# A change to a kernel

A Trainium2 kernel in raw Bass. Each change is traced through the code before it is run; then its result is given, and at the end why.

## The inputs

From the reference program:

~~~python
kernel_name = 'mk_flamingo_gated_d1_seqx_r4_59f3fa'
~~~

The reference program's inputs, by name, type and shape:

~~~text
x: float32 [4, 512, 512]
ctx_512: float32 [4, 512, 128]
g_xattn: float32 [1]
g_ffn: float32 [1]
L0_xattn_W_k: float32 [128, 128]
L0_xattn_b_k: float32 [128]
L0_xattn_ln_gamma: float32 [512]
L0_xattn_ln_beta: float32 [512]
L0_ffn_gate_w: float32 [512, 32]
L0_ffn_e_bias: float32 [32]
L0_ffn_Wu: float32 [32, 512, 256]
L0_ffn_Wd: float32 [32, 256, 512]
L0_ffn_Wsu: float32 [512, 1024]
L0_ffn_Wsd: float32 [1024, 512]
~~~

## The kernel

This version passes the check below. Parts that the changes do not touch are left out, as marked.

~~~python
from contextlib import ExitStack
import concourse.bass as bass
from concourse import mybir
P = 128
N_BATCH, SEQ, H = 4, 512, 512
DC = 128
TPB = SEQ // P
NT = N_BATCH * TPB
HB = H // P
E, INNER = 32, 256
IB = INNER // P
SI = 1024
SB = SI // P
TOPK, GROUPS, TOP_GROUPS, SCALE = 4, 4, 2, 2.5
EG = E // GROUPS
UNROLL = 4
N_TILES = -(-((NT * P * TOPK + E * (P - 1)) // P) // UNROLL) * UNROLL
W_SLOTS = 4
FAR = -1.0e30
def block_kernel(nc, x, ctx_in, g_xattn, g_ffn, w_k, b_k, ln_gamma, ln_beta,
                 gate_w, e_bias, w_up, w_down, w_sh_up, w_sh_down, out):
    f32, i32, u32 = mybir.dt.float32, mybir.dt.int32, mybir.dt.uint32
    f16, bf16 = mybir.dt.float16, mybir.dt.bfloat16
    ALU, ACT, AX = mybir.AluOpType, mybir.ActivationFunctionType, mybir.AxisListType
    ds = bass.ds
    with ExitStack() as stack:
        def sb(name, shape, dt=f32):
            return stack.enter_context(nc.sbuf_tensor(name, shape, dt))
        def bank(name):
            return stack.enter_context(nc.psum_tensor(name, [P, 512], f32))
        def sem(name):
            return stack.enter_context(nc.semaphore(name))
        h_dram = nc.dram_tensor("h_rows", (NT * P, H), f32).ap()
        y_dram = nc.dram_tensor("y_rows", (N_TILES * P, H), f32).ap()
        X = sb("X", [P, NT, H])
        X2 = X[:, :, :].rearrange("p t n -> p (t n)")
        HR = sb("HR", [P, TPB, H])
        hT = sb("hT", [P, HB, SEQ])
        wk = sb("wk", [P, DC])
        wkT = sb("wkT", [P, DC])
# ... lines 41 to 50 left out
        LG = sb("LG", [P, NT, E])
# ... lines 52 to 57 left out
        esum = sb("esum", [P, TPB])
        ecoef = sb("ecoef", [P, TPB])
        ident = sb("ident", [P, P])
        mhalf = sb("mhalf", [P, TPB])
        lower = sb("lower", [P, P], bf16)
        ones = sb("ones", [P, P], bf16)
        zeros = sb("zeros", [P, P], f16)
        iota_i = sb("iota_i", [P, P], i32)
        iota_f = sb("iota_f", [P, P])
        iota_h = sb("iota_h", [P, P], f16)
        part_i = sb("part_i", [P, 1], i32)
        part_f = sb("part_f", [P, 1])
        tok_i = sb("tok_i", [P, NT], i32)
        tok_f = sb("tok_f", [P, NT])
        lt44 = sb("lt44", [P, GROUPS, GROUPS])
        edge = sb("edge", [P, NT])
        w4 = sb("w4", [P, NT * TOPK])
        wsum = sb("wsum", [P, NT])
        n_tl = sb("n_tl", [P, E])
        tend = sb("tend", [P, E])
        base = sb("base", [P, E])
        onesE = sb("onesE", [P, E])
        s4i = sb("s4i", [P, NT * TOPK], u32)
        eid = sb("eid", [P, 4])
        eid_i = sb("eid_i", [P, 2], i32)
        tab = sb("tab", [1, 2 * P], i32)
        used_tab = sb("used_tab", [1, 2], i32)
        done_tab = sb("done_tab", [1, E], i32)
        idx_g = sb("idx_g", [P, N_TILES], u32)
        idx_now = sb("idx_now", [P, UNROLL], u32)
        yidx = sb("yidx", [P, UNROLL * TOPK], u32)
        gate_v = sb("gate_v", [P, 1])
        gate_p = sb("gate_p", [1, 2 * UNROLL + 2])
        with ExitStack() as early:
            def at(name, shape, where=early, dt=f32):
                return where.enter_context(nc.sbuf_tensor(name, shape, dt))
            wu = at("wu", [P, W_SLOTS, HB, INNER])
            wd = at("wd", [P, W_SLOTS, IB, H])
            with ExitStack() as attention:
# ... lines 97 to 100 left out
                PS = at("PS", [P, TPB, SEQ], attention)
# ... lines 102 to 108 left out
            with ExitStack() as route:
                sc = at("sc", [P, NT, E], route)
                sfc = at("sfc", [P, NT, E], route)
                sm = at("sm", [P, NT, E], route)
                gsm = at("gsm", [P, 6, NT * GROUPS], route)
                gcmp = at("gcmp", [P, 2, NT, GROUPS, GROUPS], route)
                top8 = at("top8", [P, NT, 8], route)
                idx8 = at("idx8", [P, NT, 8], route, u32)
                idxf = at("idxf", [P, NT, TOPK], route)
                chosen = at("chosen", [P, NT, E], route, bf16)
                pre = at("pre", [P, NT + 1, E], route)
                s4 = at("s4", [P, NT * TOPK], route)
                sp_i = at("sp_i", [P, 2, NT * TOPK], route, u32)
                sp_f = at("sp_f", [P, 2, NT * TOPK], route)
                with ExitStack() as choice:
                    tmp = at("tmp", [P, NT, TOPK, E], choice)
                    oneh = at("oneh", [P, NT, TOPK, E], choice)
                selA = at("selA", [P, NT, TOPK, P], route, f16)
                selB = at("selB", [P, NT, TOPK, N_TILES], route, f16)
            xg = at("xg", [P, UNROLL, H])
            xgT = at("xgT", [P, 2, HB, P])
            erel = at("erel", [P, 2, INNER])
            eact = at("eact", [P, 2, INNER])
            eactT = at("eactT", [P, 2, IB, P])
            yb = at("yb", [P, UNROLL, H])
        selA2 = selA[:, :, :, :].rearrange("p t k n -> p (t k n)")
        selB2 = selB[:, :, :, :].rearrange("p t k n -> p (t k n)")
        wu2 = wu[:, :, :, :].rearrange("p s h n -> p (s h n)")
        wd2 = wd[:, :, :, :].rearrange("p s h n -> p (s h n)")
        yg = sb("yg", [P, UNROLL, TOPK, H])
        T = [bank("T0"), bank("T1")]
        U = [bank("U0"), bank("U1")]
        D = [bank("D0"), bank("D1"), bank("D2"), bank("D3")]
        names = """d_fill d_small d_x d_ctx d_w d_h d_out
            pool_c pool_r pool_idx pool_cidx pool_sel
            dve_v dve_p dve_kv dve_pT dve_z dve_e dve_x1 dve_h dve_act dve_sh dve_hT dve_lg dve_ch
            dve_M dve_tab dve_sel dve_tabT dve_idx dve_eact dve_eT dve_y dve_cmb
            act_c act_ctxT act_kvT act_pT act_outT act_sim act_e act_r act_hT act_lgT act_sq act_sc act_xT act_er
            pe_wk pe_ctxT pe_kvT pe_kv pe_pT pe_outT pe_sim pe_up pe_down pe_hT pe_lgT pe_lg pe_rank
            pe_tab pe_ix pe_xT pe_eu pe_eT pe_ed
            sp_w""".split()
        s = {n: sem(n) for n in names}
        d_wt = [sem(f"d_wt{i}") for i in range(W_SLOTS)]
        d_xg = [sem(f"d_xg{i}") for i in range(UNROLL)]
        d_y = [sem(f"d_y{i}") for i in range(UNROLL)]
        d_yg = [sem(f"d_yg{i}") for i in range(UNROLL)]
        def wait(eng, name, n):
            eng.wait_ge(s[name], n)
        def wait_first(eng, name, n):
            eng.wait_ge(s["pool_c"], 1)
            eng.wait_ge(s[name], n)
        def load_used(eng):
            wait(eng, "dve_tab", 3)
            return eng.value_load(used_tab[0:1, 0:1], min_val=NT * TOPK, max_val=N_TILES)
        def gate_pool(pool, sem_, n, at=0):
            pool.wait_ge(sem_, n)
            pool.tensor_tensor(gate_p[:, at:at + 1], mhalf[0:1, 0:1], mhalf[0:1, 0:1], ALU.add)
        blk = stack.enter_context(nc.Block())
        @blk.sync
        def _(sp):
            small = [(wk[:, :], w_k), (bk[:, :], b_k.rearrange("(p a) -> p a", a=1)),
                     (gam[:, :], ln_gamma.rearrange("(a n) -> a n", a=1).broadcast_to([P, SEQ])),
                     (bet[:, :], ln_beta.rearrange("(a n) -> a n", a=1).broadcast_to([P, SEQ])),
                     (g_raw[:, 0:1], g_xattn.rearrange("(a n) -> a n", a=1).broadcast_to([P, 1])),
                     (g_raw[:, 1:2], g_ffn.rearrange("(a n) -> a n", a=1).broadcast_to([P, 1])),
                     (ebias[:, :], e_bias.rearrange("(a n) -> a n", a=1).broadcast_to([P, E])),
                     (gate[:, :, :], gate_w.rearrange("(h p) e -> p h e", p=P))]
            x_rows = x.rearrange("b (t p) n -> p (b t) n", p=P)
            ctx_rows = ctx_in.rearrange("b (t p) n -> p (b t) n", p=P)
            h_rows = h_dram.rearrange("(t p) n -> p t n", p=P)
            sp.dma_start(X[:, 0:TPB, :], x_rows[:, 0:TPB, :]).then_inc(s["d_x"], 16)
            sp.dma_start(ctx_b[:, :, :], ctx_rows[:, 0:TPB, :]).then_inc(s["d_ctx"], 16)
            for dst, src in small:
                sp.dma_start(dst, src).then_inc(s["d_small"], 16)
            sp.dma_start(wsu[:, :, :], w_sh_up.rearrange("(h p) n -> p h n", p=P)).then_inc(s["d_w"], 16)
            sp.dma_start(wsd[:, :, :], w_sh_down.rearrange("(k p) n -> p k n", p=P)).then_inc(s["d_w"], 16)
            with sp.Fori(1, N_BATCH) as b:
                wait(sp, "d_x", 16 * b)
                sp.dma_start(X[:, ds(TPB * b, TPB), :], x_rows[:, ds(TPB * b, TPB), :]).then_inc(s["d_x"], 16)
                wait(sp, "pe_ctxT", b)
                sp.dma_start(ctx_b[:, :, :], ctx_rows[:, ds(TPB * b, TPB), :]).then_inc(s["d_ctx"], 16)
                wait(sp, "dve_h", TPB * b)
                sp.dma_start(h_rows[:, ds(TPB * b - TPB, TPB), :], HR[:, :, :]).then_inc(s["d_h"], 16)
            wait(sp, "dve_h", NT)
            sp.dma_start(h_rows[:, NT - TPB:NT, :], HR[:, :, :]).then_inc(s["d_h"], 16)
            wu_rows = w_up.rearrange("e (h p) n -> p (e h) n", p=P)
            wd_rows = w_down.rearrange("e (k p) n -> p (e k) n", p=P)
            def load(e, slot):
                sp.dma_start(wu[:, slot, :, :], wu_rows[:, ds(e * HB, HB), :]).then_inc(d_wt[slot], 16)
                sp.dma_start(wd[:, slot, :, :], wd_rows[:, ds(e * IB, IB), :]).then_inc(d_wt[slot], 16)
            for e in range(W_SLOTS):
                load(e, e)
            for e in range(W_SLOTS - 1):
                sp.wait_ge(d_wt[e], 32)
                sp.sem_inc(s["sp_w"], 1)
            wait(sp, "dve_tab", 3)
            with sp.Fori(W_SLOTS, E - W_SLOTS + 1, W_SLOTS) as i:
                for j in range(W_SLOTS):
                    free_at = sp.value_load(done_tab[0:1, ds(i + (j - W_SLOTS), 1)], min_val=1, max_val=N_TILES + 1)
                    wait(sp, "pe_ed", free_at)
                    load(i + j, j)
                    before = (j - 1) % W_SLOTS
                    sp.wait_ge(d_wt[before], 8 * (i + (j - 1 - before)) + 32)
                    sp.sem_inc(s["sp_w"], 1)
            sp.wait_ge(d_wt[W_SLOTS - 1], 32 * (E // W_SLOTS))
            sp.sem_inc(s["sp_w"], 1)
            used = load_used(sp)
            y_groups = y_dram.rearrange("(t p) n -> p t n", p=P)
            with sp.Fori(NT * TOPK, N_TILES - UNROLL + 1, UNROLL) as i:
                with sp.If(i < used):
                    sp.sem_inc(s["d_fill"], 16)
                with sp.Else():
                    sp.dma_start(y_groups[:, ds(i, UNROLL), :], X[:, 0:UNROLL, :]).then_inc(s["d_fill"], 16)
            out_rows = out.rearrange("b (t p) n -> p (b t) n", p=P)
            with sp.Fori(0, NT) as t:
                wait(sp, "dve_cmb", TOPK * (t + 1))
                sp.dma_start(out_rows[:, ds(t, 1), :], X[:, ds(t, 1), :]).then_inc(s["d_out"], 16)
            wait(sp, "d_out", 16 * NT)
        @blk.gpsimd
        def _(pool):
            c = s["pool_c"]
            pool.memset(ident[:, :], 0.0).then_inc(c, 1)
            pool.memset(lower[:, :], 0.0).then_inc(c, 1)
            pool.memset(ones[:, :], 1.0).then_inc(c, 1)
            pool.memset(zeros[:, :], 0.0).then_inc(c, 1)
            pool.memset(mhalf[:, :], -0.5).then_inc(c, 1)
            pool.memset(lt44[:, :, :], 0.0).then_inc(c, 1)
            pool.memset(onesE[:, :], 1.0).then_inc(c, 1)
            pool.iota(iota_i[:, :], pattern=[[1, P]], base=0, channel_multiplier=0).then_inc(c, 1)
            pool.iota(part_i[:, :], pattern=[[0, 1]], base=0, channel_multiplier=1).then_inc(c, 1)
            pool.iota(tok_i[:, :], pattern=[[P, NT]], base=0, channel_multiplier=1).then_inc(c, 1)
            wait(pool, "pool_c", 10)
            pool.affine_select(out=ident[:, :], in_=ident[:, :], compare_op=ALU.not_equal, fill=1.0,
                               base=0, pattern=[[-1, P]], channel_multiplier=1).then_inc(c, 1)
            pool.affine_select(out=lower[:, :], in_=lower[:, :], compare_op=ALU.is_ge, fill=1.0,
                               base=0, pattern=[[-1, P]], channel_multiplier=1).then_inc(c, 1)
            pool.affine_select(out=lt44[:, :, :], in_=lt44[:, :, :], compare_op=ALU.is_ge, fill=1.0,
                               base=0, pattern=[[-1, GROUPS], [1, GROUPS]], channel_multiplier=0).then_inc(c, 1)
            pool.tensor_copy(iota_f[:, :], iota_i[:, :]).then_inc(c, 1)
            pool.tensor_copy(iota_h[:, :], iota_i[:, :]).then_inc(c, 1)
            pool.tensor_copy(part_f[:, :], part_i[:, :]).then_inc(c, 1)
            pool.tensor_copy(tok_f[:, :], tok_i[:, :]).then_inc(c, 1)
            pool.tensor_scalar(edge[:, :], iota_i[:, 0:NT], float(P), 0.0, ALU.mult, ALU.add).then_inc(c, 1)
            with pool.Fori(0, N_BATCH) as b:
                for j in range(3):
                    wait(pool, "dve_v", 3 * b + j + 1)
                    pool.tensor_tensor(rstd[:, j, :], veps[:, :], mhalf[:, :], ALU.pow).then_inc(s["pool_r"], 1)
            wait(pool, "dve_sel", 1)
            tk = selB[:, :, :, :].rearrange("p t k n -> p t (k n)")
            pool.tensor_tensor(tk, tk, tok_f[:, :].unsqueeze(2).broadcast_to([P, NT, TOPK * N_TILES]),
                               ALU.mult).then_inc(s["pool_sel"], 1)
            wait(pool, "dve_idx", 1)
            wait(pool, "d_h", 16 * N_BATCH)
            def gather(i, u, first):
                if not first:
                    wait_first(pool, "pe_xT", i + (u - UNROLL + 1))
                pool.tensor_copy(idx_now[:, u:u + 1], idx_g[:, ds(i + u, 1)]).then_inc(s["pool_idx"], 1)
                gate_pool(pool, s["pool_idx"], i + u + 1)
                pool.indirect_dma_start(out=xg[:, u, :], out_offset=None, in_=h_dram[:, :],
                                        in_offset=bass.IndirectOffsetOnAxis(ap=idx_now[:, u:u + 1], axis=0),
                                        bounds_check=NT * P - 1).then_inc(d_xg[u], 16)
            used = load_used(pool)
            for u in range(UNROLL):
                gather(0, u, True)
            with pool.Fori(UNROLL, N_TILES - UNROLL + 1, UNROLL) as i:
                with pool.If(i < used):
                    for u in range(UNROLL):
                        gather(i, u, False)
            stored = pool.value_load(used_tab[0:1, 1:2], min_val=16, max_val=16 * N_TILES // UNROLL)
            wait(pool, "d_fill", 16 * (N_TILES - NT * TOPK) // UNROLL)
            for u in range(UNROLL):
                gate_pool(pool, d_y[u], stored, 2 + u)
            def combine(t, first):
                for u in range(UNROLL):
                    if not first:
                        gate_pool(pool, s["dve_cmb"], TOPK * (t + (u + 1 - UNROLL)), 2 + UNROLL + u)
                    pool.tensor_copy(yidx[:, u * TOPK:(u + 1) * TOPK], s4i[:, ds((t + u) * TOPK, TOPK)])\
                        .then_inc(s["pool_cidx"], 1)
                    gate_pool(pool, s["pool_cidx"], t + u + 1, 1)
                    for k in range(TOPK):
                        at = u * TOPK + k
                        pool.indirect_dma_start(out=yg[:, u, k, :], out_offset=None, in_=y_dram[:, :],
                                                in_offset=bass.IndirectOffsetOnAxis(ap=yidx[:, at:at + 1], axis=0),
                                                bounds_check=N_TILES * P - 1).then_inc(d_yg[u], 16)
            combine(0, True)
            with pool.Fori(UNROLL, NT - UNROLL + 1, UNROLL) as t:
                combine(t, False)
        @blk.scalar
        def _(ac):
            def go(out_, in_, func, name, **kw):
                return ac.activation(out_, in_, func, **kw).then_inc(s[name], 1)
            wait(ac, "d_small", 16 * 8)
            go(g_tanh[:, :], g_raw[:, :], ACT.Tanh, "act_c")
            wait(ac, "pe_wk", 1)
            go(wkT[:, :], T[0][:, 0:DC], ACT.Copy, "act_c")
            def attend(b):
                wait(ac, "pe_ctxT", b + 1)
                go(ctxT[:, :], T[0][:, :], ACT.Copy, "act_ctxT")
                wait(ac, "pe_kvT", b + 1)
                go(kvT[:, :], U[0][:, :], ACT.Identity, "act_kvT", bias=bk[:, 0:1])
                for jb in (0, 2):
                    wait(ac, "pe_pT", TPB * b + jb + 1)
                    go(pT[:, jb, :], T[0][:, :], ACT.Copy, "act_pT")
                wait(ac, "pe_outT", b + 1)
                go(outT[:, :], U[1][:, :], ACT.Copy, "act_outT", scale=float(SEQ) ** -0.5)
                for it in range(TPB):
                    wait(ac, "pe_sim", TPB * b + it + 1)
                    go(PS[:, it, :], D[it][:, :], ACT.Copy, "act_sim")
            def relu(b, k):
                wait(ac, "pe_up", SB * b + k + 1)
                if k >= 2:
                    wait(ac, "dve_act", SB * b + k - 1)
                elif not (isinstance(b, int) and b == 0):
                    wait(ac, "dve_act", SB * b)
                go(rel[:, k % 2, :], U[k % 2][:, :], ACT.Relu, "act_r")
            def relu_last(k):
                b = N_BATCH - 1
                wait(ac, "pe_up", SB * b + k + 1)
                if k < 2:
                    wait(ac, "dve_act", SB * b)
                    wait(ac, "pe_down", SB * b)
                else:
                    wait(ac, "act_sq", k - 1)
                    wait(ac, "pe_down", SB * b + k - 1)
                go(rel[:, k % 2, :], U[k % 2][:, :], ACT.Relu, "act_r")
                wait(ac, "act_r", SB * b + k + 1)
                go(act[:, k % 2, :], rel[:, k % 2, :], ACT.Square, "act_sq")
            def exps(b, it):
                wait(ac, "dve_z", TPB * b + it + 1)
                if it >= 2:
                    wait(ac, "dve_x1", TPB * b + it - 1)
                elif not (isinstance(b, int) and b == 0):
                    wait(ac, "dve_x1", TPB * b + it - 1)
                go(ex[:, it % 2, :], t2[:, it % 2, :], ACT.Exp, "act_e",
                   bias=nmax[:, it:it + 1], accum_out=esum[:, it:it + 1])
            def ends(b):
                for it in (0, 2):
                    wait(ac, "pe_hT", TPB * b + it + 1)
                    go(hT[:, :, it * P:(it + 1) * P], T[0][:, :].rearrange("p (h n) -> p h n", h=HB),
                       ACT.Copy, "act_hT")
                wait(ac, "pe_lgT", b + 1)
                go(lgT[:, :], U[0][0:E, :], ACT.Copy, "act_lgT")
# ... lines 351 to 365 left out
            def tile_in(i, u):
                wait(ac, "pe_xT", i + u + 1)
                go(xgT[:, u % 2, :, :], T[u % 2][:, :].rearrange("p (h n) -> p h n", h=HB), ACT.Copy, "act_xT")
            def tile_relu(i, u):
                wait(ac, "pe_eu", i + u + 1)
                go(erel[:, u % 2, :], U[u % 2][:, 0:INNER], ACT.Relu, "act_er")
            def store(i, u):
                wait(ac, "dve_y", i + u + 1)
                ac.dma_start(y_dram[ds((i + u) * P, P), :], yb[:, u, :]).then_inc(d_y[u], 16)
            used = load_used(ac)
            tile_in(0, 0)
            tile_relu(0, 0)
            tile_in(0, 1)
            def tiles(i, final=False):
                for u in range(UNROLL):
                    if u + 2 < UNROLL:
                        tile_in(i, u + 2)
                    elif not final:
                        with ac.If(i + UNROLL < used):
                            tile_in(i, u + 2)
                    if u + 1 < UNROLL:
                        tile_relu(i, u + 1)
                    elif not final:
                        with ac.If(i + UNROLL < used):
                            tile_relu(i, u + 1)
                    store(i, u)
            with ac.Fori(0, N_TILES - 2 * UNROLL + 1, UNROLL) as i:
                with ac.If(i < used):
                    tiles(i)
            with ac.If(used > N_TILES - UNROLL):
                tiles(N_TILES - UNROLL, final=True)
        @blk.vector
        def _(ve):
            chain = [0]
            def link(ins):
                chain[0] += 1
                ins.then_inc(s["dve_ch"], 1)
                wait(ve, "dve_ch", chain[0])
            ve.memset(gate_v[:, :], 0.0).then_inc(s["dve_sh"], 1)
            wait(ve, "d_small", 16 * 8)
            wait(ve, "act_c", 1)
            STEPS = 40
            def batch(b, shared):
                first = isinstance(b, int) and b == 0
                n = [0]
                def step(ins):
                    n[0] += 1
                    ins.then_inc(s["dve_e"], 1)
                def settle(w=wait):
                    w(ve, "dve_e", STEPS * b + n[0])
                def Xt(it):
                    return X2[:, ds((TPB * b + it) * H, H)]
                def stats(src, eps, which):
                    for it in range(TPB):
                        step(ve.bn_stats(bst[:, it, :], src(it)))
                    settle()
                    ve.memset(gate_v[:, :], 0.0)
                    for it in range(TPB):
                        step(ve.bn_aggr(mv[:, it, :], bst[:, it, :]))
                    settle()
                    ve.tensor_scalar(veps[:, :], mv[:, :, 1], eps, None, ALU.add).then_inc(s["dve_v"], 1)
                    wait(ve, "pool_r", 3 * b + which + 1)
                wait_first(ve, "d_x", 16 * b + 16)
                stats(Xt, 1e-5, 0)
                for it in range(TPB):
                    ve.tensor_scalar(PS[:, it, :], Xt(it), mv[:, it, 0:1], rstd[:, 0, it:it + 1],
                                     ALU.subtract, ALU.mult).then_inc(s["dve_p"], 1)
                wait(ve, "pe_kv", b + 1)
                ve.tensor_copy(kv[:, :, :], T[1][:, :].rearrange("p (j d) -> p j d", d=DC)).then_inc(s["dve_kv"], 1)
# ... lines 435 to 439 left out
                for it in range(TPB):
# ... lines 441 to 450 left out
                    ve.tensor_reduce(nmax[:, it:it + 1], t2[:, it % 2, :], AX.X, ALU.max,
                                     negate=True).then_inc(s["dve_z"], 1)
                    if shared:
                        square(b - 1, 2 * it)
# ... lines 455 to 460 left out
                    ve.scalar_tensor_tensor(Xt(it), ex[:, it % 2, :], ecoef[:, it:it + 1], Xt(it),
                                            ALU.mult, ALU.add).then_inc(s["dve_x1"], 1)
                wait_first(ve, "dve_x1", TPB * b + TPB)
                stats(Xt, 1e-5, 2)
                if not first:
                    wait(ve, "d_h", 16 * b)
                for it in range(TPB):
                    ve.tensor_scalar(HR[:, it, :], Xt(it), mv[:, it, 0:1], rstd[:, 2, it:it + 1],
                                     ALU.subtract, ALU.mult).then_inc(s["dve_h"], 1)
                if shared:
                    add_shared(b - 1)
# ... lines 472 to 475 left out
                wait(ve, "pe_lg", b + 1)
                ve.tensor_copy(LG2[:, ds(b * (TPB * E), TPB * E)], U[1][:, 0:TPB * E]).then_inc(s["dve_lg"], 1)
                wait(ve, "dve_h", TPB * b + TPB)
                assert n[0] == STEPS, n
            def square(b, k):
                wait(ve, "act_r", SB * b + k + 1)
                if k >= 2:
                    wait(ve, "pe_down", SB * b + k - 1)
                elif not (isinstance(b, int) and b == 0):
                    wait(ve, "pe_down", SB * b)
                ve.scalar_tensor_tensor(act[:, k % 2, :], U[k % 2][:, :], 0.0, rel[:, k % 2, :],
                                        ALU.max, ALU.mult).then_inc(s["dve_act"], 1)
            def add_shared(b):
                wait(ve, "pe_down", SB * b + SB)
                for it in range(TPB):
                    xs = X2[:, ds((TPB * b + it) * H, H)]
                    ve.scalar_tensor_tensor(xs, D[it][:, :], g_tanh[:, 1:2], xs, ALU.mult, ALU.add)\
                      .then_inc(s["dve_sh"], 1)
            batch(0, False)
            with ve.Fori(1, N_BATCH) as b:
                batch(b, True)
            wait(ve, "act_sc", 1)
            link(ve.memset(pre[:, 0, :], 0.0))
            wait(ve, "pool_c", 18)
            grp = lambda t: t[:, :, :].rearrange("p t (g e) -> p (t g) e", e=EG)
            m1, cnt, m2, q, gs, gm = (gsm[:, j, :] for j in range(6))
            bc8 = lambda a: a.unsqueeze(2).broadcast_to([P, NT * GROUPS, EG])
            link(ve.tensor_tensor(sfc[:, :, :], sc[:, :, :], ebias[:, :].unsqueeze(1).broadcast_to([P, NT, E]), ALU.add))
            link(ve.tensor_reduce(m1, grp(sfc), AX.X, ALU.max))
            link(ve.tensor_tensor(grp(sm), grp(sfc), bc8(m1), ALU.is_equal))
            link(ve.tensor_reduce(cnt, grp(sm), AX.X, ALU.add))
            link(ve.scalar_tensor_tensor(sm[:, :, :], sm[:, :, :], FAR, sfc[:, :, :], ALU.mult, ALU.add))
            link(ve.tensor_reduce(m2, grp(sm), AX.X, ALU.max))
            link(ve.tensor_scalar(q, cnt, 2.0, FAR, ALU.is_lt, ALU.mult))
            link(ve.tensor_tensor(q, q, m1, ALU.add))
            link(ve.tensor_tensor(m2, m2, q, ALU.max))
            link(ve.tensor_tensor(gs, m1, m2, ALU.add))
            g3 = gs.rearrange("p (t g) -> p t g", g=GROUPS)
            other = g3.unsqueeze(2).broadcast_to([P, NT, GROUPS, GROUPS])
# ... lines 515 to 523 left out
            for t in range(NT):
                ve.max(top8[:, t, :], sm[:, t, :]).then_inc(s["dve_ch"], 1)
            chain[0] += NT
            wait(ve, "dve_ch", chain[0])
# ... lines 528 to 556 left out
            link(ve.tensor_tensor_scan(tend[:, :], onesE[:, :], n_tl[:, :], 0.0, ALU.mult, ALU.add))
            ve.tensor_copy(used_tab[0:1, 0:1], tend[0:1, E - 1:E]).then_inc(s["dve_tab"], 1)
            link(ve.tensor_scalar(eid[0:1, 2:3], tend[0:1, E - 1:E], float(UNROLL - 1), None, ALU.add))
            link(ve.tensor_copy(eid_i[0:1, 0:1], eid[0:1, 2:3]))
            link(ve.tensor_scalar(used_tab[0:1, 1:2], eid_i[0:1, 0:1], 2, 4, ALU.logical_shift_right,
                                  ALU.logical_shift_left))
            ve.tensor_scalar(done_tab[0:1, :], tend[0:1, :], 1.0, None, ALU.add).then_inc(s["dve_tab"], 1)
            link(ve.tensor_tensor(base[:, :], tend[:, :], n_tl[:, :], ALU.subtract))
            link(ve.tensor_scalar(base[:, :], base[:, :], float(P), None, ALU.mult))
# ... lines 566 to 573 left out
            link(ve.tensor_copy(eid[:, 1:2], eid_i[:, 1:2]))
            ve.tensor_scalar(eid[:, 0:1], eid[:, 0:1], 1.0, None, ALU.add).then_inc(s["dve_tabT"], 1)
            link(ve.tensor_tensor(tmp[:, :, :, :], oneh[:, :, :, :], byk(p16), ALU.mult))
            link(ve.tensor_reduce(s4[:, :], t3, AX.X, ALU.add))
# ... lines 578 to 581 left out
            ve.tensor_tensor(selB[:, :, :, :].rearrange("p t k n -> p (t k) n"),
                             iota_f[:, 0:N_TILES].unsqueeze(1).broadcast_to([P, NT * TOPK, N_TILES]),
                             sp_f[:, 1, :].unsqueeze(2).broadcast_to([P, NT * TOPK, N_TILES]),
                             ALU.is_equal).then_inc(s["dve_sel"], 1)
            ve.tensor_tensor(selA[:, :, :, :].rearrange("p t k n -> p (t k) n"),
                             iota_f[:, :].unsqueeze(1).broadcast_to([P, NT * TOPK, P]),
                             sp_f[:, 0, :].unsqueeze(2).broadcast_to([P, NT * TOPK, P]),
                             ALU.is_equal).then_inc(s["dve_sel"], 1)
            wait(ve, "pe_tab", 1)
            ve.tensor_copy(tab[0:1, :], T[1][0:1, 0:2 * P]).then_inc(s["dve_tab"], 1)
            add_shared(N_BATCH - 1)
            wait(ve, "pe_ix", 1)
            ve.tensor_copy(idx_g[:, :], T[0][:, 0:N_TILES]).then_inc(s["dve_idx"], 1)
            def tile_square(i, u):
                wait(ve, "act_er", i + u + 1)
                ve.scalar_tensor_tensor(eact[:, u % 2, :], U[u % 2][:, 0:INNER], 0.0, erel[:, u % 2, :],
                                        ALU.max, ALU.mult).then_inc(s["dve_eact"], 1)
            def tile_actT(i, u):
                wait(ve, "pe_eT", i + u + 1)
                ve.tensor_copy(eactT[:, u % 2, :, :],
                               D[u % 2][:, 0:INNER].rearrange("p (k n) -> p k n", k=IB)).then_inc(s["dve_eT"], 1)
            def tile_out(i, u, first):
                wait(ve, "pe_ed", i + u + 2)
                if not first:
                    ve.wait_ge(d_y[u], 4 * i)
                ve.tensor_copy(yb[:, u, :], D[2 + u % 2][:, :]).then_inc(s["dve_y"], 1)
            used = load_used(ve)
            tile_square(0, 0)
            def tiles(i, first=False, final=False):
                for u in range(UNROLL):
                    tile_actT(i, u)
                    if u + 1 < UNROLL:
                        tile_square(i, u + 1)
                    elif not final:
                        with ve.If(i + UNROLL < used):
                            tile_square(i, u + 1)
                    tile_out(i, u, first)
# ... lines 619 to 624 left out
            wait(ve, "dve_sh", 1 + NT)
            def combine(t, u):
                ve.wait_ge(d_yg[u], 4 * TOPK * t + 16 * TOPK)
                xs = X2[:, ds((t + u) * H, H)]
                for k in range(TOPK):
                    w = w4[:, ds((t + u) * TOPK + k, 1)]
                    if k:
                        wait(ve, "dve_cmb", TOPK * (t + u) + k)
                    ve.scalar_tensor_tensor(xs, yg[:, u, k, :], w, xs, ALU.mult, ALU.add)\
                      .then_inc(s["dve_cmb"], 1)
            with ve.Fori(0, NT - UNROLL + 1, UNROLL) as t:
                for u in range(UNROLL):
                    combine(t, u)
        @blk.tensor
        def _(pe):
            def mm(o, l, r, start=True, stop=True):
                return pe.matmul(o, l, r, start=start, stop=stop)
            wait(pe, "d_small", 16 * 8)
            wait(pe, "pool_c", 18)
            pe.transpose(T[0][:, 0:DC], wk[:, :], ident[:, :]).then_inc(s["pe_wk"], 1)
            wait(pe, "act_c", 2)
            def attend(b):
                first = isinstance(b, int) and b == 0
                wait(pe, "d_ctx", 16 * b + 16)
                if not first:
                    wait(pe, "act_hT", 2 * b)
                for j in range(TPB):
                    i_ = pe.transpose(T[0][:, j * P:(j + 1) * P], ctx_b[:, j, :], ident[:, :])
                i_.then_inc(s["pe_ctxT"], 1)
                wait(pe, "act_ctxT", b + 1)
                if not first:
                    wait(pe, "act_lgT", b)
                mm(U[0][:, :], wkT[:, :], ctxT[:, :]).then_inc(s["pe_kvT"], 1)
                wait(pe, "act_kvT", b + 1)
                if not first:
                    wait(pe, "dve_hT", 2 * b)
                for j in range(TPB):
                    i_ = pe.transpose(T[1][:, j * P:(j + 1) * P], kvT[:, j * P:(j + 1) * P], ident[:, :])
                i_.then_inc(s["pe_kv"], 1)
                wait(pe, "dve_p", TPB * b + TPB)
                def p_block(j):
                    for it in range(TPB):
                        i_ = pe.transpose(T[j % 2][:, it * P:(it + 1) * P], PS[:, it, j * P:(j + 1) * P], ident[:, :])
                    i_.then_inc(s["pe_pT"], 1)
                def o_block(j):
                    return mm(U[1][:, :], kv[:, j, :], pT[:, j, :], j == 0, j == TPB - 1)
                p_block(0)
                wait(pe, "dve_kv", b + 1)
                p_block(1)
                wait(pe, "act_pT", 2 * b + 1)
                p_block(2)
                if not first:
                    wait(pe, "dve_lg", b)
                o_block(0)
                wait(pe, "dve_pT", 2 * b + 1)
                p_block(3)
                o_block(1)
                wait(pe, "act_pT", 2 * b + 2)
                o_block(2)
                wait(pe, "dve_pT", 2 * b + 2)
                o_block(3).then_inc(s["pe_outT"], 1)
                wait(pe, "act_outT", b + 1)
                if not first:
                    wait(pe, "dve_sh", TPB * b - TPB + 1)
                for it in range(TPB):
                    mm(D[it][:, :], outT[:, it * P:(it + 1) * P], kvT[:, :]).then_inc(s["pe_sim"], 1)
            def shared_up(b, k):
                for h in range(HB):
                    i_ = mm(U[k % 2][:, :], wsu[:, h, k * P:(k + 1) * P], hT[:, h, :], h == 0, h == HB - 1)
                i_.then_inc(s["pe_up"], 1)
            def shared_down(b, k, last=False):
                if last:
                    wait(pe, "act_sq", k + 1)
                else:
                    wait(pe, "dve_act", SB * b + k + 1)
                for it in range(TPB):
                    i_ = mm(D[it][:, :], act[:, k % 2, it * P:(it + 1) * P], wsd[:, k, :], k == 0, k == SB - 1)
                i_.then_inc(s["pe_down"], 1)
            def shared(b, ks, last=False):
                for k in ks:
                    if k == 0:
                        shared_up(b, 0)
                    if k + 1 < SB:
                        shared_up(b, k + 1)
                    shared_down(b, k, last)
# ... lines 710 to 732 left out
            ends(0)
            wait(pe, "d_w", 32)
            with pe.Fori(1, N_BATCH) as b:
                attend(b)
# ... lines 737 to 745 left out
            ch = chosen[:, :, :].rearrange("p t e -> p (t e)")
            mm(T[0][:, :], lower[:, :], ch)
            mm(T[1][:, :], ones[:, :], ch).then_inc(s["pe_rank"], 1)
            shared(last, range(2, 5), True)
            wait(pe, "dve_tabT", 1)
            for j in range(2):
                i_ = pe.transpose(T[1][0:1, j * P:(j + 1) * P], eid[:, j:j + 1], ident[:, :])
            i_.then_inc(s["pe_tab"], 1)
            shared(last, range(5, SB), True)
            wait(pe, "dve_sel", 2)
            wait(pe, "pool_sel", 1)
            mm(T[0][:, 0:N_TILES], zeros[:, :], zeros[:, 0:N_TILES], True, False)
            with pe.Fori(0, NT) as t:
                for k in range(TOPK):
                    at = t * TOPK + k
                    mm(T[0][:, 0:N_TILES], selA2[:, ds(at * P, P)], selB2[:, ds(at * N_TILES, N_TILES)], False, False)
            mm(T[0][:, 0:N_TILES], zeros[:, :], zeros[:, 0:N_TILES], False, True).then_inc(s["pe_ix"], 1)
            used = load_used(pe)
            wait(pe, "dve_sh", 1 + NT)
            def rows(i, u):
                pe.wait_ge(d_xg[u % UNROLL], 4 * (i + (u - u % UNROLL)) + 16)
                for h in range(HB):
                    i_ = pe.transpose(T[u % 2][:, h * P:(h + 1) * P], xg[:, u % UNROLL, h * P:(h + 1) * P], ident[:, :])
                i_.then_inc(s["pe_xT"], 1)
            def w_ready(i, u):
                return pe.value_load(tab[0:1, ds(i + u, 1)], min_val=1, max_val=E)
            def w_slot(i, u):
                return pe.value_load(tab[0:1, ds(i + (u + P), 1)], min_val=0, max_val=W_SLOTS - 1)
            def up(i, u, ready, slot):
                wait(pe, "sp_w", ready)
                wait(pe, "act_xT", i + (u + 1))
                for h in range(HB):
                    i_ = mm(U[u % 2][:, 0:INNER], xgT[:, u % 2, h, :],
                            wu2[:, ds((slot * HB + h) * INNER, INNER)], h == 0, h == HB - 1)
                i_.then_inc(s["pe_eu"], 1)
            def act_t(i, u):
                wait(pe, "dve_eact", i + (u + 1))
                for k in range(IB):
                    i_ = pe.transpose(D[u % 2][:, k * P:(k + 1) * P], eact[:, u % 2, k * P:(k + 1) * P], ident[:, :])
                i_.then_inc(s["pe_eT"], 1)
            def down(i, u, slot):
                wait(pe, "dve_eT", i + (u + 1))
                for k in range(IB):
                    i_ = mm(D[2 + u % 2][:, :], eactT[:, u % 2, k, :],
                            wd2[:, ds((slot * IB + k) * H, H)], k == 0, k == IB - 1)
                i_.then_inc(s["pe_ed"], 1)
# ... lines 792 to 794 left out
            rows(0, 1)
            def tiles(i, final=False):
                for u in range(UNROLL):
                    slot = w_slot(i, u)
                    inside = u + 1 < UNROLL
                    if inside or not final:
                        ready, slot_next = w_ready(i, u + 1), w_slot(i, u + 1)
                    act_t(i, u)
                    if u + 2 < UNROLL:
                        rows(i, u + 2)
                    elif not final:
                        with pe.If(i + UNROLL < used):
                            rows(i, u + 2)
                    if inside:
                        up(i, u + 1, ready, slot_next)
                    elif not final:
                        with pe.If(i + UNROLL < used):
                            up(i, u + 1, ready, slot_next)
                    down(i, u, slot)
# ... lines 814 to 818 left out
_INS = ["x", "ctx_512", "g_xattn", "g_ffn", "L0_xattn_W_k", "L0_xattn_b_k", "L0_xattn_ln_gamma",
        "L0_xattn_ln_beta", "L0_ffn_gate_w", "L0_ffn_e_bias", "L0_ffn_Wu", "L0_ffn_Wd", "L0_ffn_Wsu",
        "L0_ffn_Wsd"]
def kernel(**inputs):
# ... lines 823 to 827 left out
    for name in _INS:
        a = np.ascontiguousarray(inputs[name])
        arrays[f"in_{name}"] = a
        args.append(nc.dram_tensor(f"in_{name}", a.shape, mybir.dt.from_np(a.dtype), kind="ExternalInput").ap())
    out = nc.dram_tensor("out", inputs["x"].shape, mybir.dt.float32, kind="ExternalOutput").ap()
# ... lines 833 to 836 left out
~~~

## The check

Each version is built for the chip and then run in the instruction-level simulator with its race detector on. The run must end, and the outputs must be finite and agree with the reference within bounds. A version can fail by a data race, a semaphore race, a deadlock, NaN or inf, wrong values, a read of memory that it has not written, or a refusal by the build. The simulator fills memory that was never written with NaN and refuses most reads of bytes that still belong to an earlier tile.

## Change 1, to the kernel above

~~~diff
--- before.py
+++ after.py
@@ -31,7 +31,7 @@
         def sem(name):
             return stack.enter_context(nc.semaphore(name))
         h_dram = nc.dram_tensor("h_rows", (NT * P, H), f32).ap()
-        y_dram = nc.dram_tensor("y_rows", (N_TILES * P, H), f32).ap()
+        y_dram = nc.dram_tensor("y_rows", ((TOPK * NT + N_TILES) * P, H), f32).ap()
         X = sb("X", [P, NT, H])
         X2 = X[:, :, :].rearrange("p t n -> p (t n)")
         HR = sb("HR", [P, TPB, H])
@@ -61,7 +61,7 @@
         mhalf = sb("mhalf", [P, TPB])
         lower = sb("lower", [P, P], bf16)
         ones = sb("ones", [P, P], bf16)
-        zeros = sb("zeros", [P, P], f16)
+        zeros = sb("zeros", [P, TOPK * N_TILES], f16)
         iota_i = sb("iota_i", [P, P], i32)
         iota_f = sb("iota_f", [P, P])
         iota_h = sb("iota_h", [P, P], f16)
@@ -77,15 +77,20 @@
         tend = sb("tend", [P, E])
         base = sb("base", [P, E])
         onesE = sb("onesE", [P, E])
-        s4i = sb("s4i", [P, NT * TOPK], u32)
         eid = sb("eid", [P, 4])
         eid_i = sb("eid_i", [P, 2], i32)
         tab = sb("tab", [1, 2 * P], i32)
         used_tab = sb("used_tab", [1, 2], i32)
         done_tab = sb("done_tab", [1, E], i32)
         idx_g = sb("idx_g", [P, N_TILES], u32)
+        idx_s = sb("idx_s", [P, N_TILES], u32)
         idx_now = sb("idx_now", [P, UNROLL], u32)
-        yidx = sb("yidx", [P, UNROLL * TOPK], u32)
+        ids_now = sb("ids_now", [P, UNROLL], u32)
+        spare_i = sb("spare_i", [P, N_TILES], i32)
+        spare_f = sb("spare_f", [P, N_TILES])
+        tsum = sb("tsum", [P, N_TILES])
+        tpos = sb("tpos", [P, TOPK, N_TILES])
+        tofs = sb("tofs", [P, 2, N_TILES])
         gate_v = sb("gate_v", [P, 1])
         gate_p = sb("gate_p", [1, 2 * UNROLL + 2])
         with ExitStack() as early:
@@ -118,6 +123,7 @@
                 chosen = at("chosen", [P, NT, E], route, bf16)
                 pre = at("pre", [P, NT + 1, E], route)
                 s4 = at("s4", [P, NT * TOPK], route)
+                s4i = at("s4i", [P, NT * TOPK], route, u32)
                 sp_i = at("sp_i", [P, 2, NT * TOPK], route, u32)
                 sp_f = at("sp_f", [P, 2, NT * TOPK], route)
                 with ExitStack() as choice:
@@ -139,8 +145,8 @@
         T = [bank("T0"), bank("T1")]
         U = [bank("U0"), bank("U1")]
         D = [bank("D0"), bank("D1"), bank("D2"), bank("D3")]
-        names = """d_fill d_small d_x d_ctx d_w d_h d_out
-            pool_c pool_r pool_idx pool_cidx pool_sel
+        names = """d_small d_x d_ctx d_w d_h d_out
+            pool_c pool_r pool_idx pool_ids pool_sel
             dve_v dve_p dve_kv dve_pT dve_z dve_e dve_x1 dve_h dve_act dve_sh dve_hT dve_lg dve_ch
             dve_M dve_tab dve_sel dve_tabT dve_idx dve_eact dve_eT dve_y dve_cmb
             act_c act_ctxT act_kvT act_pT act_outT act_sim act_e act_r act_hT act_lgT act_sq act_sc act_xT act_er
@@ -212,18 +218,20 @@
                     sp.sem_inc(s["sp_w"], 1)
             sp.wait_ge(d_wt[W_SLOTS - 1], 32 * (E // W_SLOTS))
             sp.sem_inc(s["sp_w"], 1)
-            used = load_used(sp)
-            y_groups = y_dram.rearrange("(t p) n -> p t n", p=P)
-            with sp.Fori(NT * TOPK, N_TILES - UNROLL + 1, UNROLL) as i:
-                with sp.If(i < used):
-                    sp.sem_inc(s["d_fill"], 16)
-                with sp.Else():
-                    sp.dma_start(y_groups[:, ds(i, UNROLL), :], X[:, 0:UNROLL, :]).then_inc(s["d_fill"], 16)
-            out_rows = out.rearrange("b (t p) n -> p (b t) n", p=P)
-            with sp.Fori(0, NT) as t:
-                wait(sp, "dve_cmb", TOPK * (t + 1))
-                sp.dma_start(out_rows[:, ds(t, 1), :], X[:, ds(t, 1), :]).then_inc(s["d_out"], 16)
-            wait(sp, "d_out", 16 * NT)
+            y_rows = y_dram[0:TOPK * NT * P, :].rearrange("(k t p) n -> p t k n", p=P, t=NT)
+            stored = sp.value_load(used_tab[0:1, 1:2], min_val=16, max_val=16 * N_TILES // UNROLL)
+            for u in range(UNROLL):
+                sp.wait_ge(d_y[u], stored)
+            def fetch(t, u, first=False):
+                if not first:
+                    wait(sp, "dve_cmb", TOPK * (t + (u + 1 - UNROLL)))
+                for k in range(TOPK):
+                    sp.dma_start(yg[:, u, k, :], y_rows[:, ds(t + u, 1), k, :]).then_inc(d_yg[u], 16)
+            for u in range(UNROLL):
+                fetch(0, u, True)
+            with sp.Fori(UNROLL, NT - UNROLL + 1, UNROLL) as t:
+                for u in range(UNROLL):
+                    fetch(t, u)
         @blk.gpsimd
         def _(pool):
             c = s["pool_c"]
@@ -236,7 +244,7 @@
             pool.memset(onesE[:, :], 1.0).then_inc(c, 1)
             pool.iota(iota_i[:, :], pattern=[[1, P]], base=0, channel_multiplier=0).then_inc(c, 1)
             pool.iota(part_i[:, :], pattern=[[0, 1]], base=0, channel_multiplier=1).then_inc(c, 1)
-            pool.iota(tok_i[:, :], pattern=[[P, NT]], base=0, channel_multiplier=1).then_inc(c, 1)
+            pool.iota(tok_i[:, :], pattern=[[P, NT]], base=1, channel_multiplier=1).then_inc(c, 1)
             wait(pool, "pool_c", 10)
             pool.affine_select(out=ident[:, :], in_=ident[:, :], compare_op=ALU.not_equal, fill=1.0,
                                base=0, pattern=[[-1, P]], channel_multiplier=1).then_inc(c, 1)
@@ -244,10 +252,14 @@
                                base=0, pattern=[[-1, P]], channel_multiplier=1).then_inc(c, 1)
             pool.affine_select(out=lt44[:, :, :], in_=lt44[:, :, :], compare_op=ALU.is_ge, fill=1.0,
                                base=0, pattern=[[-1, GROUPS], [1, GROUPS]], channel_multiplier=0).then_inc(c, 1)
+            pool.iota(spare_i[:, :], pattern=[[P, N_TILES]], base=TOPK * NT * P + 1, channel_multiplier=1)\
+                .then_inc(c, 1)
             pool.tensor_copy(iota_f[:, :], iota_i[:, :]).then_inc(c, 1)
             pool.tensor_copy(iota_h[:, :], iota_i[:, :]).then_inc(c, 1)
             pool.tensor_copy(part_f[:, :], part_i[:, :]).then_inc(c, 1)
             pool.tensor_copy(tok_f[:, :], tok_i[:, :]).then_inc(c, 1)
+            wait(pool, "pool_c", 14)
+            pool.tensor_copy(spare_f[:, :], spare_i[:, :]).then_inc(c, 1)
             pool.tensor_scalar(edge[:, :], iota_i[:, 0:NT], float(P), 0.0, ALU.mult, ALU.add).then_inc(c, 1)
             with pool.Fori(0, N_BATCH) as b:
                 for j in range(3):
@@ -267,32 +279,26 @@
                 pool.indirect_dma_start(out=xg[:, u, :], out_offset=None, in_=h_dram[:, :],
                                         in_offset=bass.IndirectOffsetOnAxis(ap=idx_now[:, u:u + 1], axis=0),
                                         bounds_check=NT * P - 1).then_inc(d_xg[u], 16)
+            def scatter(i, u):
+                wait_first(pool, "dve_y", i + (u + 1))
+                pool.tensor_copy(ids_now[:, u:u + 1], idx_s[:, ds(i + u, 1)]).then_inc(s["pool_ids"], 1)
+                gate_pool(pool, s["pool_ids"], i + u + 1, 1)
+                pool.indirect_dma_start(out=y_dram[:, :], in_=yb[:, u, :], in_offset=None,
+                                        out_offset=bass.IndirectOffsetOnAxis(ap=ids_now[:, u:u + 1], axis=0),
+                                        bounds_check=(TOPK * NT + N_TILES) * P - 1).then_inc(d_y[u], 16)
             used = load_used(pool)
             for u in range(UNROLL):
                 gather(0, u, True)
-            with pool.Fori(UNROLL, N_TILES - UNROLL + 1, UNROLL) as i:
+            wait(pool, "dve_idx", 2)
+            with pool.Fori(0, N_TILES - 2 * UNROLL + 1, UNROLL) as i:
                 with pool.If(i < used):
                     for u in range(UNROLL):
-                        gather(i, u, False)
-            stored = pool.value_load(used_tab[0:1, 1:2], min_val=16, max_val=16 * N_TILES // UNROLL)
-            wait(pool, "d_fill", 16 * (N_TILES - NT * TOPK) // UNROLL)
-            for u in range(UNROLL):
-                gate_pool(pool, d_y[u], stored, 2 + u)
-            def combine(t, first):
+                        with pool.If(i + UNROLL < used):
+                            gather(i + UNROLL, u, False)
+                        scatter(i, u)
+            with pool.If(used > N_TILES - UNROLL):
                 for u in range(UNROLL):
-                    if not first:
-                        gate_pool(pool, s["dve_cmb"], TOPK * (t + (u + 1 - UNROLL)), 2 + UNROLL + u)
-                    pool.tensor_copy(yidx[:, u * TOPK:(u + 1) * TOPK], s4i[:, ds((t + u) * TOPK, TOPK)])\
-                        .then_inc(s["pool_cidx"], 1)
-                    gate_pool(pool, s["pool_cidx"], t + u + 1, 1)
-                    for k in range(TOPK):
-                        at = u * TOPK + k
-                        pool.indirect_dma_start(out=yg[:, u, k, :], out_offset=None, in_=y_dram[:, :],
-                                                in_offset=bass.IndirectOffsetOnAxis(ap=yidx[:, at:at + 1], axis=0),
-                                                bounds_check=N_TILES * P - 1).then_inc(d_yg[u], 16)
-            combine(0, True)
-            with pool.Fori(UNROLL, NT - UNROLL + 1, UNROLL) as t:
-                combine(t, False)
+                    scatter(N_TILES - UNROLL, u)
         @blk.scalar
         def _(ac):
             def go(out_, in_, func, name, **kw):
@@ -369,9 +375,6 @@
             def tile_relu(i, u):
                 wait(ac, "pe_eu", i + u + 1)
                 go(erel[:, u % 2, :], U[u % 2][:, 0:INNER], ACT.Relu, "act_er")
-            def store(i, u):
-                wait(ac, "dve_y", i + u + 1)
-                ac.dma_start(y_dram[ds((i + u) * P, P), :], yb[:, u, :]).then_inc(d_y[u], 16)
             used = load_used(ac)
             tile_in(0, 0)
             tile_relu(0, 0)
@@ -388,12 +391,16 @@
                     elif not final:
                         with ac.If(i + UNROLL < used):
                             tile_relu(i, u + 1)
-                    store(i, u)
             with ac.Fori(0, N_TILES - 2 * UNROLL + 1, UNROLL) as i:
                 with ac.If(i < used):
                     tiles(i)
             with ac.If(used > N_TILES - UNROLL):
                 tiles(N_TILES - UNROLL, final=True)
+            out_rows = out.rearrange("b (t p) n -> p (b t) n", p=P)
+            with ac.Fori(0, NT) as t:
+                wait(ac, "dve_cmb", TOPK * (t + 1))
+                ac.dma_start(out_rows[:, ds(t, 1), :], X[:, ds(t, 1), :]).then_inc(s["d_out"], 16)
+            wait(ac, "d_out", 16 * NT)
         @blk.vector
         def _(ve):
             chain = [0]
@@ -496,7 +503,7 @@
                 batch(b, True)
             wait(ve, "act_sc", 1)
             link(ve.memset(pre[:, 0, :], 0.0))
-            wait(ve, "pool_c", 18)
+            wait(ve, "pool_c", 20)
             grp = lambda t: t[:, :, :].rearrange("p t (g e) -> p (t g) e", e=EG)
             m1, cnt, m2, q, gs, gm = (gsm[:, j, :] for j in range(6))
             bc8 = lambda a: a.unsqueeze(2).broadcast_to([P, NT * GROUPS, EG])
@@ -591,7 +598,16 @@
             ve.tensor_copy(tab[0:1, :], T[1][0:1, 0:2 * P]).then_inc(s["dve_tab"], 1)
             add_shared(N_BATCH - 1)
             wait(ve, "pe_ix", 1)
-            ve.tensor_copy(idx_g[:, :], T[0][:, 0:N_TILES]).then_inc(s["dve_idx"], 1)
+            tk4 = T[0][:, 0:TOPK * N_TILES].rearrange("p (k n) -> p k n", k=TOPK)
+            link(ve.tensor_reduce(tsum[:, :], tk4.rearrange("p k n -> p n k"), AX.X, ALU.add))
+            link(ve.tensor_scalar(tpos[:, :, :], tk4, 0.0, float(NT * P), ALU.is_gt, ALU.mult))
+            ve.tensor_scalar(idx_g[:, :], tsum[:, :], -1.0, 0.0, ALU.add, ALU.max).then_inc(s["dve_idx"], 1)
+            link(ve.tensor_tensor(tpos[:, :, :], tpos[:, :, :],
+                                  iota_f[:, 0:TOPK].unsqueeze(2).broadcast_to([P, TOPK, N_TILES]), ALU.mult))
+            link(ve.tensor_reduce(tofs[:, 0, :], tpos[:, :, :].rearrange("p k n -> p n k"), AX.X, ALU.add))
+            link(ve.scalar_tensor_tensor(tofs[:, 0, :], tsum[:, :], -1.0, tofs[:, 0, :], ALU.add, ALU.add))
+            link(ve.scalar_tensor_tensor(tofs[:, 1, :], tsum[:, :], 0.0, spare_f[:, :], ALU.is_equal, ALU.mult))
+            ve.tensor_tensor(idx_s[:, :], tofs[:, 0, :], tofs[:, 1, :], ALU.add).then_inc(s["dve_idx"], 1)
             def tile_square(i, u):
                 wait(ve, "act_er", i + u + 1)
                 ve.scalar_tensor_tensor(eact[:, u % 2, :], U[u % 2][:, 0:INNER], 0.0, erel[:, u % 2, :],
@@ -640,7 +656,7 @@
             def mm(o, l, r, start=True, stop=True):
                 return pe.matmul(o, l, r, start=start, stop=stop)
             wait(pe, "d_small", 16 * 8)
-            wait(pe, "pool_c", 18)
+            wait(pe, "pool_c", 20)
             pe.transpose(T[0][:, 0:DC], wk[:, :], ident[:, :]).then_inc(s["pe_wk"], 1)
             wait(pe, "act_c", 2)
             def attend(b):
@@ -754,12 +770,14 @@
             shared(last, range(5, SB), True)
             wait(pe, "dve_sel", 2)
             wait(pe, "pool_sel", 1)
-            mm(T[0][:, 0:N_TILES], zeros[:, :], zeros[:, 0:N_TILES], True, False)
+            table = T[0][:, 0:TOPK * N_TILES]
+            mm(table, zeros[:, 0:P], zeros[:, :], True, False)
             with pe.Fori(0, NT) as t:
                 for k in range(TOPK):
                     at = t * TOPK + k
-                    mm(T[0][:, 0:N_TILES], selA2[:, ds(at * P, P)], selB2[:, ds(at * N_TILES, N_TILES)], False, False)
-            mm(T[0][:, 0:N_TILES], zeros[:, :], zeros[:, 0:N_TILES], False, True).then_inc(s["pe_ix"], 1)
+                    mm(T[0][:, k * N_TILES:(k + 1) * N_TILES], selA2[:, ds(at * P, P)],
+                       selB2[:, ds(at * N_TILES, N_TILES)], False, False)
+            mm(table, zeros[:, 0:P], zeros[:, :], False, True).then_inc(s["pe_ix"], 1)
             used = load_used(pe)
             wait(pe, "dve_sh", 1 + NT)
             def rows(i, u):
~~~

### Trace

1. The hunks, in order.
 - `y_dram` grows from 96 to 64 + 96 = 160 tiles of 128 rows, with `N_TILES` = 96.
 - `zeros` becomes [128, 384] f16.
 - `s4i` moves into `route`. `yidx` goes. `idx_s`, `ids_now`, `spare_i`, `spare_f`, `tsum`, `tpos`, `tofs` arrive.
 - Semaphores `d_fill` and `pool_cidx` go; `pool_ids` arrives.
 - SP loses the fill and the output stores. It gains `fetch`, plain loads of `y_rows` into `yg`.
 - Pool: `tok_i` starts at 1, a spare iota and copy are added, gathers and new `scatter`s alternate, and `combine` goes.
 - ScalarE loses `store` and gains the output DMAs.
 - VectorE derives `idx_g` and `idx_s` from 384 columns of T[0]; its `pool_c` wait and TensorE's become 20.
 - TensorE builds four 96-column tables in T[0].

2. Constants: (8192 + 4064) // 128 = 95, rounded up to 96. The table is 4 * 96 = 384 fp32, 1536 bytes, inside one 2 KiB bank. The PSUM page of the Trainium skill says that a starting matmul clears the bits of the whole bank and sets those it writes. The first `mm(table, ..., True, False)` writes all 384 columns with zeros, so each later matmul on `k * N_TILES` accumulates onto zero. No second start occurs in the group.

3. Table values: `selB` is f16 and now holds token + 1, at most 2048, which f16 represents exactly. A slot (row p, tile n) belongs to one (token, k), so at most one k is nonzero and `tsum` is token + 1 or 0.
 For token 300, k = 2: `tpos` becomes 2 * 2048, and `tofs[0]` = 300 + 4096 = 4396. `y_rows` reads "(k t p)": k = 2, t = 2, p = 44 gives 4096 + 256 + 44 = 4396.
 For padding: `tofs[0]` = -1 and the spare is 8193 + 128n + p, giving 8192 + 128n + p. The last is 8192 + 12287 = 20479, equal to the bounds check 160 * 128 - 1. `idx_g` for padding is max(-1, 0) = 0. Indices do not repeat within a scatter or between scatters.

4. VectorE ordering: `tsum` and `tpos` both read T[0] and are both linked before `idx_g` raises `dve_idx` to 1. Could TensorE overwrite T[0] too soon? `rows` waits for `d_xg`, the gather waits for `dve_idx` 1, so both reads are complete. Each later dependent operation is linked, and `idx_s` raises `dve_idx` to 2, for which Pool waits before any scatter. Each instruction has one PSUM input.

5. Pool constants: 10 first writes, 3 selects = 13, spare iota = 14, four copies = 18, `spare_f` = 19, `edge` = 20. `wait(pool, "pool_c", 14)` covers the iota on a queue where each core works in order, and both consumers wait for 20. The use of `tok_f` follows `dve_sel`, which follows that 20.

6. Scatter loop, trip i = 0: gather(4, 0) waits `pe_xT` 1; scatter(0, 0) waits `dve_y` 1; and so on to u = 3. Trip i = 40: gather(44, 1) waits `pe_xT` 42; scatter(40, 1) waits `dve_y` 42. Trip i = 88 gathers tiles from 92 only if 92 < used, and the tail scatters 92 to 95 under the same condition. Each `d_y[u]` receives 16 per group with i < used, that is 16 * ceil(used / 4). `used_tab[1]` holds ((used + 3) >> 2) << 4, the same number.

7. Can the interleaving deadlock? TensorE in `tiles(i)` at u = 3 needs `rows(i, 5)`, so gather(i + 4, 1), which stands behind scatter(i, 0). That needs `dve_y` i + 1, hence `down(i, 0)`, issued in TensorE's own u = 0. At u = 0 of the next group, `rows(i + 4, 2)` stands behind scatter(i, 1), whose `down(i, 1)` is done. At u = 1, `rows(i + 4, 3)` stands behind scatter(i, 2), likewise done. VectorE's `tile_out` waits `d_y[u]` at 4i, which is the previous group's scatter. No cycle closes.

8. Reuse of `ids_now[:, u]` and `yb[:, u, :]`: `dve_y` i + u + 1 arrives only after `ve.wait_ge(d_y[u], 4 * i)`, so the previous scatter of that slot has landed. One DMA per slot is in flight, which keeps `d_y[u]` unambiguous.

9. Are the scatters themselves ordered? Scatter(0, 1) does not wait for `d_y[0]`, and the DMA page of the Trainium skill says that DMAs on one queue are not ordered. Both name `out=y_dram[:, :]`. The rows actually written are disjoint by step 3, so no byte has two writers. A detector that charges the whole tensor to each scatter would object. The old `d_fill` wrote tiles that no index reached, which hints at such a whole-tensor view for gathers. The Trainium skill does not say how that is judged, so this stays a risk of B.

10. SP `fetch`: all four `d_y` waits stand before the first read of `y_dram`, and all 8192 real rows were scattered. `yg` is allocated after `early` closes, and its 32 KiB matches `wu` plus `wd`, so it may lie over them. Their last readers are the `up` and `down` matmuls, reached through `pe_ed`, `dve_y` and `d_y`. The weight loads were awaited by SP itself through every `d_wt`.
 For t = 4, u = 0 the wait is `dve_cmb` 4, the end of token tile 0's combine. VectorE's waits are 64 then 128 on `d_yg[0]`, full counts of four DMAs.

11. Shapes: `yg[:, u, k, :]` is [128, 512] and `y_rows[:, ds(t + u, 1), k, :]` is [128, 1, 512]. The element counts and order agree. Whether the builder demands equal rank is not shown; this is a smaller risk of H.

12. `used_tab[0:1, 1:2]` on SP: its write is linked before the second `dve_tab`, and SP earlier waited for 3. The ScalarE output of tile t waits `dve_cmb` 4(t + 1), so X is final for that tile, and the end waits `d_out` 256.

13. Space: new bytes are 512 + 384 + 16 + 384 + 384 + 384 + 1536 + 768 = 4368, less 320 removed, net 4048 per partition. `route` gains 256. The full total cannot be formed because allocations in lines 41 to 57 and 97 to 108 are left out. `s4i` in `route` is no longer read by Pool, and later tiles over it start only after `dve_idx`.

14. Weighing: values, counts, waits and reuse all close. The riskiest new access is the set of unordered scatters into `y_dram`; for the real bytes it is closed by the unique index from `idx_s`, the sum of `tofs[:, 0, :]` and `tofs[:, 1, :]`. If a failure comes, a data race reported there is likeliest, then a refusal over step 11. The forecast is a pass with moderate confidence.

Verdict before the run: it passes the check (chance of passing: 64 in 100).

### Result

The version passed the check.

## Why change 1 passed

A near version failed with a data race:

~~~text
PsumBankConflict: PSUM bank conflict (core 0): PE WRITE(T0) and the earlier DVE READ(T0) both use PSUM bank 0, partitions 0-31, and nothing orders them: the earlier instruction is DVE instruction #419 and engine PE is only synchronized with DVE instructions through #418.
Prior Instruction I-1583 : DVE TensorScalarPtr out=[dt.float32@tpos_set:[[384, 128], [1, 384]]] in=[dt.float32@T0_set:[[512, 128], [1, 384]], 0, 2048] op0=AluOpType.is_gt reverse0=False op1=AluOpType.mult reverse1=False apply_transpose=False is_tensor_scalar_addr=False is_scalar_tensor_tensor=False is_tensor_tensor_scan=False negate_second_output=False  update:S[dve_ch]++1
[cut]
~~~

From that version to this one:

~~~diff
--- before.py
+++ after.py
@@ -601,6 +601,6 @@
             tk4 = T[0][:, 0:TOPK * N_TILES].rearrange("p (k n) -> p k n", k=TOPK)
             link(ve.tensor_reduce(tsum[:, :], tk4.rearrange("p k n -> p n k"), AX.X, ALU.add))
+            link(ve.tensor_scalar(tpos[:, :, :], tk4, 0.0, float(NT * P), ALU.is_gt, ALU.mult))
             ve.tensor_scalar(idx_g[:, :], tsum[:, :], -1.0, 0.0, ALU.add, ALU.max).then_inc(s["dve_idx"], 1)
-            link(ve.tensor_scalar(tpos[:, :, :], tk4, 0.0, float(NT * P), ALU.is_gt, ALU.mult))
             link(ve.tensor_tensor(tpos[:, :, :], tpos[:, :, :],
                                   iota_f[:, 0:TOPK].unsqueeze(2).broadcast_to([P, TOPK, N_TILES]), ALU.mult))
~~~

The most fragile place is bank 0, where TensorE reuses `T[0]` after VectorE has read the four tables. Two VectorE instructions read it through `tk4`: the `tensor_reduce` into `tsum` and the `tensor_scalar` into `tpos`. For the first reuse, TensorE's only printed path back to them is the chain `idx_g` → `dve_idx` 1 → `wait(pool, "dve_idx", 1)` → gather → `d_xg` → `rows`, whose transposes write `T[u % 2]`.

The line that keeps this right is `link(ve.tensor_scalar(tpos[:, :, :], tk4, ...))`, standing ahead of `idx_g`. `link` makes VectorE wait on `dve_ch`, so both bank reads have completed before `idx_g` can raise `dve_idx` to 1.

In the near version that line followed `idx_g`. The message names that `tpos` instruction, DVE #419, as the earlier read, and says PE is synchronized only through #418; #418 is likely `idx_g`. The PE write is likely the first `rows` transpose into `T[0]`, whose call is not printed.

The rule comes from the message and the PSUM page of the Trainium skill: two engines must not use one bank and quadrant at once, so the signal that releases the bank must follow its last reader. By that page two such accesses that overlap in time are an error on a chip too (not run).

The trace in hindsight. Step 4 decided it: it followed `rows` to `d_xg` to the gather to `dve_idx` 1 and placed both `T[0]` reads before it, which is exactly the edge the near version lacked. Its words "Each instruction has one PSUM input" are false: of the eight VectorE instructions there, two read PSUM, through `tk4`, and the other six read SBUF only.

Step 14 named the unordered scatters as the riskiest access, while the near run shows the order around `T[0]` was the fragile one. The pass settles, for the simulator, step 9's whole-tensor doubt and, for the build, step 11's doubt about operand rank. Step 13's space total rested on left-out allocations; the build accepted it. Step 7's `down` counts lean on a left-out `pe_ed` offset.

To carry over. When a change adds a second reader of a PSUM bank, check that the increment which lets TensorE write the bank again comes after every reader has completed, not only after the reader that feeds the released value.
